# A change to a kernel

A Trainium2 kernel in raw Bass. Each change is traced through the code before it is run; then its result is given, and at the end why.

## The inputs

The reference program's inputs, by name, type and shape:

~~~text
L0_attn_x: float32 [2, 2048, 256]
L0_attn_Wqkv_w: float32 [768, 256]
L0_attn_Wqkv_b: float32 [768]
L0_attn_proj: float32 [24, 16]
L0_attn_out_w: float32 [256, 256]
L0_attn_out_b: float32 [256]
L0_ffn_cn_w1: float32 [256, 256]
L0_ffn_cn_b1: float32 [256]
L0_ffn_cn_w2: float32 [256, 128]
L0_ffn_cn_b2: float32 [128]
L0_ffn_cn_w3: float32 [128, 64]
L0_ffn_cn_b3: float32 [64]
L0_ffn_cn_w4: float32 [64, 1]
L0_ffn_cn_b4: float32 [1]
L0_ffn_gc_w1: float32 [256, 128]
L0_ffn_gc_b1: float32 [128]
L0_ffn_gc_w2: float32 [128, 64]
L0_ffn_gc_b2: float32 [64]
L0_ffn_gc_w3: float32 [64, 1]
L0_ffn_gc_b3: float32 [1]
L0_ffn_adaptive_range: float32 [1]
~~~

## The kernel

This version passes the check below. Parts that the changes do not touch are left out, as marked.

~~~python
from contextlib import ExitStack
from math import sqrt
import concourse.bass as bass
from concourse import mybir
ds = bass.ds
ALU = mybir.AluOpType
ACT = mybir.ActivationFunctionType
F32 = mybir.dt.float32
F16 = mybir.dt.float16
BF16 = mybir.dt.bfloat16
AX_X = mybir.AxisListType.X
P = 128
LN_EPS = 1e-5
FEATURE_EPS = 1e-4
MASKED = -30000.0
D1, D2, D3 = 256, 128, 64
PACKED = {}
for _name, _width in (("w1", 2 * D1), ("w2", 2 * D2), ("w3", D3), ("w4", 1), ("b1", 2), ("b2", 1), ("b3", 1), ("b4", 1),
                      ("g1", 2 * P), ("g2", D3), ("g3", 1), ("gb1", 1), ("gb2", 1), ("gb3", 1), ("rng", 1)):
# ... lines 20 to 26 stand in the diff
    NBLK = BATCH * SEQ // P
    BLK_B = SEQ // P
    HALVES = DM // P
    TILE = 512
    TILES_B = SEQ // TILE
    BLK_T = TILE // P
# ... lines 33 to 37 left out
    with ExitStack() as keep:
        def sb(name, shape, dt, scope=keep):
            return scope.enter_context(nc.sbuf_tensor(name, shape, dt))
        def psum(name, shape, scope, dt=F32):
# ... lines 42 to 46 left out
        ident = sb("ident", [P, P], F32)
# ... lines 48 to 94 left out
        def ffn(name, first, last, stage=None):
            TILES = BATCH * TILES_B
            assert CYCLES == 3 and TILES_B == 4 and BATCH == 2 and MCH == HALVES == 2
            HALF = TILE // 2
# ... lines 99 to 643 left out
        STRIP = 32
        PER_G = P // STRIP
        GROUPS = HEADS // PER_G
        HALF_HEADS = HEADS // 2
        SCALE = DH ** -0.5
        X_SCALE = sqrt(SCALE)
        FSCALE = 4096.0
        UNSCALE = 1.0 / (FSCALE * FSCALE)
        WSCALE = 64.0
        LOCAL_SHARE = 1.0 - SCALE
        assert DH == 16 and FEAT == 24 and GROUPS == 4 and PER_G == 4
        def first_ffn_and_attention():
            with ExitStack() as scope:
                w_v = [sb(f"w_v_{part}", [P, HALVES, DM], F16, scope) for part in ("high", "low")]
                w_qf = [sb(f"w_qf_{part}", [P, HALVES, HEADS * FEAT], F16, scope) for part in ("high", "low")]
                attn_kept = sb("attn_kept", [P, KEPT_COLS], F32, scope)
                w_o = attn_kept[:, 0:HALVES * DM].rearrange("p (k n) -> p k n", k=HALVES)
                b_v, b_o = attn_kept[:, 2 * DM:3 * DM], attn_kept[:, 3 * DM:4 * DM]
# ... lines 662 to 671 stand in the diff
                mask_q = sb("mask_q", [P, P], BF16, scope)
                triangles = sb("triangles", [P, 2, STRIP], BF16, scope)
# ... lines 674 to 681 stand in the diff
                    PARTS_TOKENS = NBLK * P
                    early_blocks = 5 * BLK_T
                    rows = sb("stage_rows", [P, STAGE_COLS], F32, outer)
                    wq_rows = rows[:, 0:HALVES * DM].rearrange("p (i c) -> p i c", i=HALVES)
                    wT = [rows[:, (1 + i) * HALVES * DM:(2 + i) * HALVES * DM].rearrange("p (k n) -> p k n", k=HALVES)
                          for i in range(3)]
# ... lines 688 to 700 stand in the diff
                    ones_sq = sb("ones_sq", [P, P], F32, outer)
                    strip_head = sb("strip_head", [P, PER_G], F32, outer)
                    split = sb("qk_split", [P, 2, 4, HALVES, TILE], F16, outer)
# ... lines 704 to 728 left out
                    def k32(n):
                        return stage["yz"][:, 0, n % 2, :, :]
                    def k_sq(n):
                        return stage["yz"][:, 1, n % 2, :, :]
                    def q32():
                        return stage["yz"][:, 2, 0, :, :]
                    def q_sq():
                        return stage["yz"][:, 2, 1, :, :]
                    def logs_of(n):
                        return (stage["yz"][:, 3, :, :, :] if n % 2 == 0 else stage["y_next"][:, 0:2, :, :])\
                            .rearrange("p a b q -> p (a b) q")
# ... lines 740 to 743 left out
                    def norm_bank():
                        return stage["ps4"][:, 1, :]
                    def log_bank(s):
                        return stage["ps2" if s % 2 == 0 else "ps3"][:, :]
# ... lines 748 to 752 left out
                    def on_sync(sp):
                        sp.dma_start(rows[:, :], attn_rows).then_inc(loaded, 16)
# ... lines 755 to 780 stand in the diff
                        nc.gpsimd.memset(ones_sq[:, :], 1.0).then_inc(blank, 1)
                        pool.wait_ge(blank, 1)
                        selected = [0]
                        def select(view, op, fill, base, pattern, mult):
                            selected[0] += 1
                            nc.gpsimd.affine_select(out=view, in_=view, compare_op=op, fill=fill, base=base,
# ... lines 787 to 794 stand in the diff
                        for r in range(PER_G):
                            strip_rows = slice(r * STRIP, (r + 1) * STRIP)
                            select(ident_strips[strip_rows, :, :], ALU.not_equal, 1.0, 0, [[0, PER_G], [-1, STRIP]], 1)
# ... lines 798 to 806 stand in the diff
                    def low_parts(pool):
                        for n in range(STAGES):
                            for ready, high, source, part in ((k_low_ready, k_high_ready, k32(n), 1), (q_low_ready, q_high_ready, q32(), 3)):
                                pool.wait_ge(high, n + 1)
# ... lines 811 to 831 left out
                    def weights_high(act):
# ... lines 833 to 835 left out
                        for k in range(HALVES):
                            act.wait_ge(feat_product, k + 1)
                            nc.scalar.activation(w_qf[0][:, k, :], stage["ps1"][:, k, 0:HEADS * FEAT], ACT.Copy,
                                                 scale=X_SCALE * WSCALE).then_inc(high_kept, 1)
                    def prepare(dve):
                        dve.wait_ge(loaded, 32)
# ... lines 842 to 857 stand in the diff
                            nc.vector.scalar_tensor_tensor(pair[1][:, :, :], src, scale, pair[0][:, :, :], ALU.mult, ALU.subtract)
                        for k in range(HALVES):
                            dve.wait_ge(high_kept, 3 + k + 1)
                            low = nc.vector.scalar_tensor_tensor(w_qf[1][:, k, :], stage["ps1"][:, k, 0:HEADS * FEAT],
# ... lines 862 to 867 left out
                    def on_tensor(pe):
# ... lines 869 to 890 left out
                        def logs(n):
                            pe.wait_ge(k_sq_ready, n + 1)
                            for i in range(HALVES):
                                for j, (left, right) in enumerate(((lift_k, k32(n)), (lift_sq, k_sq(n)))):
                                    for q in range(2):
# ... lines 896 to 901 left out
                                        if j == 1:
                                            m.then_inc(log_product, 1)
                        def norms(n):
# ... lines 905 to 912 stand in the diff
# ... lines 913 to 946 left out
                    def on_scalar(act):
                        def splits(n, which):
# ... lines 949 to 957 left out
                            if n >= 2:
                                act.wait_ge(split_stored[n % 2], 16 * 12 * (n // 2))
                            nc.scalar.activation(split[:, n % 2, part, :, :], source, ACT.Copy).then_inc(ready, 1)
                        def keep_logs(n):
# ... lines 962 to 971 stand in the diff
# ... lines 972 to 1000 left out
                    def x_lows(dve, n):
                        for pair in range(2):
                            dve.wait_ge(x_high_ready, 2 * n + pair + 1)
                            at = (n * BLK_T + 2 * pair) * P
                            nc.vector.tensor_tensor(x_low[:, :, at:at + 2 * P].rearrange("p h (j c) -> p h j c", j=2),
                                                    stage["ps_turn"][:, pair, :, :].rearrange("p j (h c) -> p h j c", h=HALVES),
                                                    x_high[:, :, at:at + 2 * P].rearrange("p h (j c) -> p h j c", j=2),
# ... lines 1008 to 1014 stand in the diff
# ... lines 1015 to 1076 left out
                def attention_blocks(outer):
                    RING = 4
                    LAST = NBLK - 1
                    ITEMS, ROWS, GS = 4, 2, 2
# ... lines 1081 to 1091 left out
                    def added_until(n):
                        return sum(adds_state(i) for i in range(n + 1))
# ... lines 1094 to 1101 left out
                    with ExitStack() as scope:
                        q_parts = [sb(f"q_{part}", [P, 3, GROUPS, P], F16, scope) for part in ("high", "low")]
# ... lines 1104 to 1106 left out
                        qf_tok = sb("qf_tok", [P, HEADS, FEAT], F32, scope)
                        qf_pad = sb("qf_pad", [P, HEADS, STRIP], F32, scope)
                        qf_max = sb("qf_max", [P, HEADS], F32, scope)
                        g_scale = sb("g_scale", [P, HEADS], F32, scope)
                        log_blk = sb("log_blk", [P, GROUPS, P], F32, scope)
# ... lines 1112 to 1117 left out
                        qf_parts = [sb(f"qf_{part}", [P, 2, GROUPS, P], F16, scope) for part in ("high", "low")]
                        qf_high, qf_low = qf_parts
                        neg_max = sb("neg_max", [P, GROUPS, PER_G], BF16, scope)
                        max_rows = sb("max_rows", [HEADS, P], BF16, scope)
# ... lines 1122 to 1136 left out
                        pairs = [psum(f"pair{i}", [P, 2, 512], scope) for i in range(3)]
# ... lines 1138 to 1144 stand in the diff
                        cleared = S("cleared")
                        qk_loaded = [S(f"qk_loaded{i}") for i in range(3)]
                        vq_product, v_ready, qf_ready = S("vq_product"), S("v_ready"), S("qf_ready")
                        qf_max_ready, qf_shifted, g_scale_ready = S("qf_max_ready"), S("qf_shifted"), S("g_scale_ready")
# ... lines 1149 to 1165 left out
                        def wait(eng, signal, count):
                            if count > 0:
                                eng.wait_ge(signal, count)
# ... lines 1169 to 1172 left out
                        with nc.Block() as block:
# ... lines 1174 to 1206 left out
                            def _(sp):
                                def load_queries_keys(n):
# ... lines 1209 to 1230 stand in the diff
                                            ends = dict(start=(k == 0 and i == 0), stop=(k == HALVES - 1 and i == 2))
                                            nc.tensor.matmul(dst[:, 0, 0:DM], x_part[:, k, n * P:(n + 1) * P], w_v[part][:, k, :],
                                                             **ends)
                                            m = nc.tensor.matmul(dst[:, 1, 0:HEADS * FEAT], x_part[:, k, n * P:(n + 1) * P],
                                                                 w_qf[part][:, k, :], **ends)
                                    m.then_inc(vq_product, 1)
# ... lines 1237 to 1247 left out
                                def query_scores(n, g):
                                    if g == 0:
                                        pe.wait_ge(qk_loaded[n % 3], 48 * (n // 3 + 1))
                                        wait(pe, p_ready, GROUPS * (n - 1))
# ... lines 1252 to 1257 stand in the diff
                                    dst = pairs[Q_PAIR[g]]
# ... lines 1259 to 1308 left out
                                def feature_scores(n, g):
                                    if g == 0:
                                        pe.wait_ge(qf_low_ready, n + 1)
# ... lines 1312 to 1321 stand in the diff
                                        pe.wait_ge(f_ready, GROUPS * n + 3)
                                    dst = pairs[F_PAIR[g]]
# ... lines 1324 to 1366 left out
                                def weighted_probs(n, half):
                                    pe.wait_ge(p_ready, GROUPS * n + 2 * half + 2)
                                    if half == 0:
                                        pe.wait_ge(v_ready, n + 1)
                                        wait(pe, local_kept, n)
# ... lines 1372 to 1378 stand in the diff
                                        pe.wait_ge(p_ready, GROUPS * n + 1)
                                    if g == 2:
                                        wait(pe, ctx_parts, 2 * n)
                                        pe.wait_ge(qs_max, GROUPS * min(n + 1, LAST) + 2)
                                    if g == 3:
                                        wait(pe, y_ready, n)
# ... lines 1385 to 1399 stand in the diff
                                        for gi in range(GS):
# ... lines 1401 to 1432 left out
                                for s in range(NBLK + 1):
# ... lines 1434 to 1439 stand in the diff
                                        feature_scores(before, 0)
# ... lines 1441 to 1445 left out
                                    if older >= 0:
# ... lines 1447 to 1454 stand in the diff
                                    if now:
                                        query_scores(s, 2)
# ... lines 1457 to 1476 stand in the diff
                                turn_sums(LAST, SUM_PAIR)
                                pe.wait_ge(f_ready, GROUPS * NBLK)
                                turn_context(LAST, TURN_PAIR)
# ... lines 1480 to 1492 stand in the diff
                                    act.wait_ge(log_loaded, 16 * (n + 1))
                                    for g in range(GROUPS):
                                        a = nc.scalar.activation(log_blk[:, g, :], log_blk[:, g, :], ACT.Exp,
                                                                 bias=neg_kmax[:, n:n + 1, g:g + 1].rearrange("p a b -> p (a b)"))
# ... lines 1497 to 1514 left out
                                def turned_features(n):
                                    act.wait_ge(turned, n + 1)
                                    dst = pairs[TURN_PAIR]
                                    wait(act, state_read, read_until(n - 2))
                                    wait(act, qf_low_ready, n - 1)
                                    nc.scalar.activation(flat(qf32[:, n % 2, :, :]), dst[:, 0, :], ACT.Copy)\
# ... lines 1521 to 1526 stand in the diff
                                        .then_inc(qf_high_ready, 1)
# ... lines 1528 to 1532 left out
                                def probabilities(n, g):
                                    act.wait_ge(ks_product, GROUPS * n + g + 1)
                                    wait(act, local_done, 2 * n - 1 + g // 2)
                                    src = pairs[K_PAIR[g]][:, :, :].rearrange("p b (g s q) -> p (b g) s q", s=2, q=P)
                                    if len(sides(n)) == 2:
                                        nc.scalar.activation(probs[:, g, :, :, :].rearrange("p h s q -> p (h s q)"),
                                                             src.rearrange("p h s q -> p (h s q)"), ACT.Exp)\
                                            .then_inc(p_ready, 1)
                                    else:
                                        nc.scalar.activation(probs[:, g, :, 0, :], src[:, :, 0, :], ACT.Exp)\
# ... lines 1543 to 1549 stand in the diff
                                    act.wait_ge(lift_arg_ready, n + 1)
                                    wait(act, norm_parts, 2 * (n - 2))
                                    nc.scalar.activation(lift_exp[:, n % 3, :], lift_arg[:, :], ACT.Exp)\
                                        .then_inc(lift_exp_ready, 1)
                                def keep_sums(n):
                                    act.wait_ge(local_done, 2 * (n + 1))
                                    wait(act, sums_turned, n)
# ... lines 1557 to 1592 stand in the diff
                                    src = pairs[VALUE_PAIR]
                                    dve.wait_ge(vq_product, n + 1)
                                    wait(dve, qf_pad_ready, n)
                                    nc.vector.scalar_tensor_tensor(
# ... lines 1597 to 1605 stand in the diff
                                                                   src[:, 0, 0:DM].rearrange("p (h d) -> p h d", d=DH), 1.0 / WSCALE,
# ... lines 1607 to 1612 stand in the diff
                                    nc.vector.tensor_tensor(g_scale[:, :], qf_max[:, :],
                                                            g_base[:, n:n + 1, :].rearrange("p a h -> p (a h)"), ALU.add)\
                                        .then_inc(g_scale_ready, 1)
                                def pad_features(n):
                                    dve.wait_ge(qf_exp_ready, n + 1)
                                    wait(dve, turned, n)
                                    nc.vector.tensor_scalar(qf_pad[:, :, 0:FEAT], qf_tok[:, :, :], FEATURE_EPS, FSCALE,
                                                            ALU.add, ALU.mult).then_inc(qf_pad_ready, 1)
                                def maximum(n, g):
                                    half, rows = divmod(g, 2)
                                    dve.wait_ge(qs_product, GROUPS * n + g + 1)
                                    if g == 0:
                                        wait(dve, max_turned, n)
                                        wait(dve, lift_arg_ready, n)
                                    width = P if len(sides(n)) == 1 else WINDOW
                                    nc.vector.tensor_reduce(
                                        neg_max[:, GS * half:GS * (half + 1), ROWS * rows:ROWS * (rows + 1)]
                                        .rearrange("p g b -> p b g"),
                                        pairs[Q_PAIR[g]][:, :, :].rearrange("p b (g k) -> p b g k", g=GS)[:, :, :, 0:width],
                                        AX_X, ALU.max, negate=True).then_inc(qs_max, 1)
                                def lift_argument(n):
                                    dve.wait_ge(qs_max, GROUPS * (n + 1))
                                    dve.wait_ge(g_scale_ready, n + 1)
                                    wait(dve, lift_exp_ready, n)
                                    nc.vector.scalar_tensor_tensor(lift_arg[:, :], flat(neg_max[:, :, :]), -1.0,
                                                                   g_scale[:, :], ALU.mult, ALU.subtract)\
                                        .then_inc(lift_arg_ready, 1)
# ... lines 1640 to 1704 left out
                                for s in range(NBLK + 1):
# ... lines 1706 to 1711 stand in the diff
                                        maximum(s, 1)
                                    if before >= 0:
                                        masked_features(before, 1)
# ... lines 1715 to 1735 stand in the diff
                                normalise(LAST, SUM_PAIR)
# ... lines 1737 to 1746 left out
    def chunks(w):
        return w.reshape(-1, P, w.shape[-1]).transpose(1, 0, 2).reshape(P, -1)
    def column(v, rows=P):
# ... lines 1750 to 1755 left out
    return np.ascontiguousarray(np.concatenate([parts[name] for name in PACKED], axis=1))
def pack_attention(inputs, np):
    wqkv, bqkv, proj, wout, bout = (np.asarray(inputs["L0_attn_" + n], dtype=np.float32)
                                    for n in ("Wqkv_w", "Wqkv_b", "proj", "out_w", "out_b"))
    dm = wqkv.shape[1]
    def chunks(w):
        return w.reshape(-1, P, w.shape[-1]).transpose(1, 0, 2).reshape(P, -1)
    heads = np.zeros((P, P // DH, FEAT), np.float32)
# ... lines 1764 to 1771 stand in the diff
    import numpy as _np
# ... lines 1773 to 1776 left out
    stage, kept = pack_attention(inputs, _np)
# ... lines 1778 to 1788 left out
~~~

## The check

Each version is built for the chip and then run in the instruction-level simulator with its race detector on. The run must end, and the outputs must be finite and agree with the reference within bounds. A version can fail by a data race, a semaphore race, a deadlock, NaN or inf, wrong values, a read of memory that it has not written, or a refusal by the build. The simulator fills memory that was never written with NaN and refuses most reads of bytes that still belong to an earlier tile.

## Change 1, to the kernel above

~~~diff
--- before.py
+++ after.py
@@ -20,7 +20,7 @@
     PACKED[_name] = (sum(w for _, w in PACKED.values()), _width)
 PACKED_COLS = sum(w for _, w in PACKED.values())
 HEADS, DH, FEAT = 16, 16, 24
-STAGE_COLS = 4 * 512 + 8 * FEAT + 4
+STAGE_COLS = 4 * 512 + 8 * FEAT + 128 + 6
 KEPT_COLS = 512 + 256 + 256
 def macaron_kernel(nc, x_in, attn_rows, attn_kept_in, ffn_packed, out):
     BATCH, SEQ, DM = x_in.shape
@@ -662,10 +662,10 @@
                 b_qf = sb("b_qf", [P, HEADS * FEAT], F32, scope)
                 x_parts = xn_ch[:, :, :].bitcast(F16)
                 x_high, x_low = x_parts[:, :, 0:NBLK * P], x_parts[:, :, NBLK * P:2 * NBLK * P]
-                k_dram = nc.dram_tensor("k_strips", (PER_G, 2, DH, GROUPS, NBLK * P), F16, kind="Internal").ap()
-                q_dram = [nc.dram_tensor(f"q_strips_{part}", (PER_G, 2, DH, GROUPS, NBLK * P), F16, kind="Internal").ap()
-                          for part in ("high", "low")]
-                log_k = nc.dram_tensor("log_k", (NBLK, P, GROUPS, P), F32, kind="Internal").ap()
+                STRIPS = (NBLK // BLK_T, PER_G, 2, DH, 2, HALVES, TILE)
+                k_dram = nc.dram_tensor("k_strips", STRIPS, F16, kind="Internal").ap()
+                q_dram = [nc.dram_tensor(f"q_strips_{part}", STRIPS, F16, kind="Internal").ap() for part in ("high", "low")]
+                log_k = nc.dram_tensor("log_k", (NBLK // BLK_T, P, GROUPS, TILE), F32, kind="Internal").ap()
                 neg_kmax = sb("neg_kmax", [P, NBLK, GROUPS], F32, scope)
                 g_base = sb("g_base", [P, NBLK, HEADS], F32, scope)
                 ident16 = sb("ident16", [P, P], BF16, scope)
@@ -674,8 +674,7 @@
                 ident_strips = sb("ident_strips", [P, PER_G, STRIP], BF16, scope)
                 stair_own_l = sb("stair_own_l", [P, P], BF16, scope)
                 stair_prev_l = sb("stair_prev_l", [P, P], BF16, scope)
-                stair_own_r = sb("stair_own_r", [P, HEADS, P], BF16, scope)
-                stair_prev_r = sb("stair_prev_r", [P, HEADS, P], BF16, scope)
+                stair_r = sb("stair_r", [P, HEADS, 2, P], BF16, scope)
                 gmask = sb("gmask", [P, 2, P], BF16, scope)
                 def projections(outer):
                     STAGES = NBLK // BLK_T
@@ -688,13 +687,15 @@
                     at = 4 * HALVES * DM
                     proj_bd = rows[:, at:at + HALF_HEADS * FEAT].rearrange("p (h m) -> p h m", m=FEAT)
                     at += HALF_HEADS * FEAT
-                    bq_col, bk_col = rows[:, at:at + HALVES], rows[:, at + HALVES:at + 2 * HALVES]
+                    bq_col, bq_strips, bk_strips = (rows[:, at + i * HALVES:at + (i + 1) * HALVES] for i in range(3))
+                    at += 3 * HALVES
+                    lift_rows = rows[:, at:at + P].rearrange("p (r m) -> p r m", m=STRIP)
                     w_q = [sb(f"w_q_{part}", [P, HALVES, DM], F16, outer) for part in ("high", "low")]
                     w_k = [sb(f"w_k_{part}", [P, HALVES, DM], F16, outer) for part in ("high", "low")]
                     bq_rep = sb("bq_rep", [P, HALVES, P], F32, outer)
                     bq_scaled = sb("bq_scaled", [P, HALVES], F32, outer)
                     unscale = sb("unscale", [P, 1], F32, outer)
-                    halve = sb("halve", [P, HALF_HEADS, STRIP], F32, outer)
+                    head_ones = sb("head_ones", [P, 2, PER_G], F32, outer)
                     head_sum = sb("head_sum", [P, HALF_HEADS], F32, outer)
                     lift_k = sb("lift_k", [P, PER_G, STRIP], F32, outer)
                     lift_sq = sb("lift_sq", [P, PER_G, STRIP], F32, outer)
@@ -755,26 +756,25 @@
                         sp.dma_start(attn_kept[:, :], attn_kept_in).then_inc(loaded, 16)
                     def stores(sp):
                         for n in range(STAGES):
-                            tokens = slice(n * TILE, (n + 1) * TILE)
                             jobs = ((k_high_ready, 0, k_dram, (0,)), (k_low_ready, 1, k_dram, (1,)),
                                     (q_high_ready, 2, q_dram[0], (0, 1)), (q_low_ready, 3, q_dram[1], (0, 1)))
                             for ready, part, dst, dups in jobs:
                                 sp.wait_ge(ready, n + 1)
                                 for dup in dups:
                                     for q in range(2):
-                                        sp.dma_start(dst[:, dup, :, q::2, tokens], split[q * P // 2:(q + 1) * P // 2, n % 2, part, :, :])\
-                                            .then_inc(split_stored[n % 2], 16)
+                                        sp.dma_start(dst[n, :, dup, :, q, :, :].rearrange("r d i t -> d r (i t)"),
+                                                     split[q * P // 2:(q + 1) * P // 2, n % 2, part, :, :]
+                                                     .rearrange("p i t -> p (i t)")).then_inc(split_stored[n % 2], 16)
                             sp.wait_ge(log_kept, (n + 1) * GROUPS)
-                            sp.dma_start(log_k[n * BLK_T:(n + 1) * BLK_T, :, :, :].rearrange("a p g q -> p g a q"),
-                                         logs_of(n).rearrange("p g (a q) -> p g a q", q=P)).then_inc(log_stored[n % 2], 16)
+                            sp.dma_start(log_k[n, :, :, :], logs_of(n)).then_inc(log_stored[n % 2], 16)
                         for par in range(2):
                             sp.wait_ge(split_stored[par], 16 * 12 * (STAGES // 2))
                             sp.wait_ge(log_stored[par], 16 * (STAGES // 2))
                     def on_gpsimd(pool):
                         zero = [(ident16[:, :], 0.0), (mask_q[:, :], 0.0), (triangles[:, :, :], 0.0), (ident_strips[:, :, :], 0.0),
                                 (stair_own_l[:, :], 1.0), (stair_prev_l[:, :], 1.0),
-                                (stair_own_r[:, :, :], 0.0), (stair_prev_r[:, :, :], 0.0), (gmask[:, 0, :], LOCAL_SHARE),
-                                (gmask[:, 1, :], 1.0), (halve[:, :, :], -SCALE / 2), (strip_head[:, :], 0.0),
+                                (stair_r[:, :, :, :], 0.0), (gmask[:, 0, :], LOCAL_SHARE),
+                                (gmask[:, 1, :], 1.0), (strip_head[:, :], 0.0),
                                 (row_max[:, :], 0.0), (unscale[:, :], 1.0 / WSCALE)]
                         for view, value in zero:
                             nc.gpsimd.memset(view, value)
@@ -787,8 +787,6 @@
                                                     pattern=pattern, channel_multiplier=mult)\
                                 .then_inc(drawn, 1)
                             pool.wait_ge(drawn, selected[0])
-                        select(halve[:, :, :], ALU.is_ge, 0.0, 0, [[-DH, HALF_HEADS], [0, STRIP]], 1)
-                        select(halve[:, :, :], ALU.is_ge, 0.0, DH - 1, [[DH, HALF_HEADS], [0, STRIP]], -1)
                         select(strip_head[:, :], ALU.not_equal, 1.0, 0, [[-STRIP, PER_G]], 1)
                         select(ident16[:, :], ALU.not_equal, 1.0, 0, [[-1, P]], 1)
                         select(mask_q[:, :], ALU.is_ge, MASKED, 0, [[-1, P]], 1)
@@ -798,9 +796,9 @@
                             select(triangles[strip_rows, 0, :], ALU.is_ge, MASKED, 0, [[1, STRIP]], -1)
                             select(triangles[strip_rows, 1, :], ALU.is_ge, MASKED, 0, [[-1, STRIP]], 1)
                         select(stair_own_l[:, :], ALU.is_ge, 0.0, 0, [[1, P]], -1)
-                        select(stair_prev_l[:, :], ALU.is_ge, 0.0, 0, [[-1, P]], 1)
-                        select(stair_own_r[:, :, :], ALU.not_equal, MASKED, -1, [[0, HEADS], [-1, P]], 1)
-                        select(stair_prev_r[:, :, :], ALU.not_equal, MASKED, 1, [[0, HEADS], [-1, P]], 1)
+                        select(stair_prev_l[:, :], ALU.is_ge, 0.0, P - 1, [[-1, P]], -1)
+                        select(stair_r[:, :, 0, :], ALU.not_equal, MASKED, -1, [[0, HEADS], [-1, P]], 1)
+                        select(stair_r[:, :, 1, :], ALU.not_equal, MASKED, -P, [[0, HEADS], [1, P]], 1)
                         select(gmask[:, 0, :], ALU.is_ge, 0.0, 0, [[1, P]], -1)
                         select(gmask[:, 1, :], ALU.is_gt, LOCAL_SHARE, 0, [[1, P]], -1)
                         nc.gpsimd.memset(ident16[0:1, 0:1], 1.0).then_inc(tables, 1)
@@ -842,16 +840,18 @@
                         dve.wait_ge(tables, 1)
                         nc.vector.tensor_copy(bq_rep[:, :, :], bq_col.unsqueeze(2).broadcast_to([P, HALVES, P]))\
                             .then_inc(prepared, 1)
-                        nc.vector.tensor_scalar(bq_scaled[:, :], bq_col, SCALE, None, ALU.mult)
-                        nc.vector.tensor_scalar(head_sum[:, :], halve[:, :, 0:1].rearrange("p h a -> p (h a)"), 1.0 / (SCALE * SCALE),
+                        nc.vector.tensor_scalar(bq_scaled[:, :], bq_strips, SCALE, None, ALU.mult)
+                        nc.vector.tensor_reduce(head_ones[:, :, :], ident.rearrange("p (q d r) -> p q r d", q=2, d=DH),
+                                                AX_X, ALU.add).then_inc(prepared, 1)
+                        dve.wait_ge(prepared, 2)
+                        nc.vector.tensor_scalar(head_sum[:, :], head_ones[:, :, :].rearrange("p q r -> p (q r)"), -0.5 / SCALE,
                                                 None, ALU.mult)
+                        nc.vector.tensor_scalar(lift_k[:, :, :], lift_rows, X_SCALE, None, ALU.mult)
                         for q in range(2):
-                            own, mine = slice(q * P // 2, (q + 1) * P // 2), slice(q * PER_G, (q + 1) * PER_G)
-                            nc.vector.tensor_scalar(lift_k[own, :, 0:FEAT], proj_bd[own, mine, :], X_SCALE, None, ALU.mult)
-                            nc.vector.tensor_scalar(lift_k[own, :, FEAT:STRIP],
-                                                    proj_bd[own, mine, 0:1].broadcast_to([P // 2, PER_G, STRIP - FEAT]),
-                                                    X_SCALE, None, ALU.mult)
-                            nc.vector.tensor_copy(lift_sq[own, :, :], halve[own, mine, :])
+                            own = slice(q * P // 2, (q + 1) * P // 2)
+                            nc.vector.tensor_scalar(lift_sq[own, :, :],
+                                                    head_ones[own, q:q + 1, :].rearrange("p a r -> p (a r)").unsqueeze(2)
+                                                    .broadcast_to([P // 2, PER_G, STRIP]), -SCALE / 2, None, ALU.mult)
                     def weights_low(dve):
                         for i, (pair, src, scale) in enumerate(zip((w_q, w_k, w_v), wT, SCALES)):
                             dve.wait_ge(high_kept, i + 1)
@@ -905,8 +905,9 @@
                             pe.wait_ge(q_sq_ready, n + 1)
                             for j in range(BLK_T):
                                 for i in range(HALVES):
-                                    at = (n * BLK_T + j) * HEADS + i * HALF_HEADS
-                                    m = nc.tensor.matmul(norm_bank()[:, at:at + HALF_HEADS], q_sq()[:, i, j * P:(j + 1) * P],
+                                    at = (n * BLK_T + j) * HEADS
+                                    heads = norm_bank()[:, at:at + HEADS].rearrange("p (q i r) -> p q i r", q=2, i=HALVES)
+                                    m = nc.tensor.matmul(heads[:, :, i, :], q_sq()[:, i, j * P:(j + 1) * P],
                                                          head_sum[:, :], start=True, stop=True)
                             m.then_inc(norm_product, 1)
                         pe.wait_ge(weights_done, 2)
@@ -962,10 +963,11 @@
                             if n >= 2:
                                 act.wait_ge(log_stored[n % 2], 16 * (n // 2))
                                 act.wait_ge(log_max, n - 1)
-                            for g in range(GROUPS):
-                                s = GROUPS * n + g
-                                act.wait_ge(log_product, s + 1)
-                                nc.scalar.activation(logs_of(n)[:, g, :], log_bank(s), ACT.Copy).then_inc(log_kept, 1)
+                            for i in range(HALVES):
+                                for q in range(2):
+                                    s = GROUPS * n + 2 * i + q
+                                    act.wait_ge(log_product, s + 1)
+                                    nc.scalar.activation(logs_of(n)[:, 2 * q + i, :], log_bank(s), ACT.Copy).then_inc(log_kept, 1)
                         for n in range(STAGES + 1):
                             if n < STAGES:
                                 splits(n, 0)
@@ -1008,7 +1010,7 @@
                                                     ALU.subtract).then_inc(x_low_ready, 1)
                     def on_vector(dve):
                         def keep(n, which):
-                            target, bias = ((k32(n), bk_col), (q32(), bq_scaled[:, :]))[which]
+                            target, bias = ((k32(n), bk_strips), (q32(), bq_scaled[:, :]))[which]
                             if which == 0:
                                 count(dve, log_product, GROUPS * (n - 1))
                                 count(dve, k_sq_ready, n - 1)
@@ -1138,7 +1140,7 @@
                         ps_local = psum("ps_local", [P, GROUPS * P], scope)
                         ps_global = psum("ps_global", [P, GROUPS * P], scope)
                         Q_PAIR, K_PAIR, F_PAIR = (0, 0, 2, 2), (1, 1, 0, 0), (2, 2, 1, 1)
-                        SUM_PAIR, VALUE_PAIR, OUT_PAIR, TURN_PAIR, MAX_PAIR = 0, 1, 0, 1, 2
+                        SUM_PAIR, VALUE_PAIR, OUT_PAIR, TURN_PAIR, MAX_PAIR = 0, 2, 0, 1, 2
                         PASSES = ((0, x_high), (1, x_high), (0, x_low))
                         def S(name):
                             return sem("a_" + name, scope)
@@ -1209,22 +1211,32 @@
                                     if n > LAST:
                                         return
                                     wait(sp, ks_product, GROUPS * (n - 2))
-                                    tokens = slice(n * P, (n + 1) * P)
+                                    tile, tokens = n // BLK_T, slice(n % BLK_T * P, (n % BLK_T + 1) * P)
                                     for dst, src in ((k_mix[:, :, n % RING, :], k_dram), (q_high[:, n % 3, :, :], q_dram[0]),
                                                      (q_low[:, n % 3, :, :], q_dram[1])):
-                                        sp.dma_start(dst, src[:, :, :, :, tokens].rearrange("r s d g q -> (r s d) g q"))\
+                                        sp.dma_start(dst, src[tile, :, :, :, :, :, tokens].rearrange("r s d q i t -> (r s d) (q i) t"))\
                                             .then_inc(qk_loaded[n % 3], 16)
-                                load_queries_keys(0)
-                                load_queries_keys(1)
+                                def load_logs(n):
+                                    if n > LAST:
+                                        return
+                                    wait(sp, kf32_ready, n)
+                                    tile, tokens = n // BLK_T, slice(n % BLK_T * P, (n % BLK_T + 1) * P)
+                                    sp.dma_start(log_blk[:, :, :], log_k[tile, :, :, tokens]).then_inc(log_loaded, 16)
+                                for n in range(2):
+                                    load_logs(n)
+                                    load_queries_keys(n)
                                 for n in range(NBLK):
+                                    sp.wait_ge(max_rows_ready, n + 1)
+                                    sp.dma_start(stair_r[0:1, :, :, :], max_rows[:, :].unsqueeze(1).broadcast_to([HEADS, 2, P]))\
+                                        .then_inc(max_placed, 16)
                                     load_queries_keys(n + 2)
-                                    sp.wait_ge(max_rows_ready, n + 1)
-                                    sp.dma_start(stair_own_r[0:1, :, :], max_rows[:, :]).then_inc(max_placed, 16)
-                                    sp.dma_start(stair_prev_r[P - 1:P, :, :], max_rows[:, :]).then_inc(max_placed, 16)
+                                    load_logs(n + 2)
+                                sp.wait_ge(log_loaded, 16 * NBLK)
                             @block.tensor
                             def _(pe):
                                 def values(n):
-                                    wait(pe, p_ready, GROUPS * (n - 1) + 2)
+                                    wait(pe, max_rows_ready, n)
+                                    wait(pe, state_ready, added_until(n - 3))
                                     dst = pairs[VALUE_PAIR]
                                     for k in range(HALVES):
                                         for i, (part, x_part) in enumerate(PASSES):
@@ -1252,6 +1264,7 @@
                                     if g == 1:
                                         pe.wait_ge(qs_max, GROUPS * n + 1)
                                     if g == 2:
+                                        pe.wait_ge(v_ready, n + 1)
                                         wait(pe, f_ready, GROUPS * (n - 1) + 2)
                                     if g == 3:
                                         pe.wait_ge(qs_max, GROUPS * n + 3)
@@ -1312,10 +1325,10 @@
                                         pe.wait_ge(kf_low_ready, n + 1)
                                         pe.wait_ge(max_rows_ready, n + 1)
                                         wait(pe, state_ready, added_until(n - 2))
+                                        pe.wait_ge(v_ready, min(n + 2, NBLK))
                                     if g == 1:
                                         pe.wait_ge(f_ready, GROUPS * n + 1)
                                     if g == 2:
-                                        pe.wait_ge(v_ready, min(n + 2, NBLK))
                                         pe.wait_ge(p_ready, GROUPS * n + 2)
                                     if g == 3:
                                         pe.wait_ge(kf_tok_ready, min(n + 2, NBLK))
@@ -1372,7 +1385,7 @@
                                     weighted(n, half, ps_local, probs, local_done, False)
                                 def key_scores(n, g):
                                     if g == 0:
-                                        pe.wait_ge(max_placed, 32 * (n + 1))
+                                        pe.wait_ge(max_placed, 16 * (n + 1))
                                         pe.wait_ge(kf_tok_ready, n + 1)
                                         wait(pe, f_ready, GROUPS * n)
                                     if g == 1:
@@ -1385,15 +1398,14 @@
                                         pe.wait_ge(p_ready, GROUPS * n + 3)
                                     dst = pairs[K_PAIR[g]]
                                     half, rows = divmod(g, 2)
-                                    stairs = ((stair_own_l, stair_own_r), (stair_prev_l, stair_prev_r))
+                                    stairs = (stair_own_l, stair_prev_l)
+                                    steps = stair_r[:, :, :, :].rearrange("p (g r) s q -> p g r s q", r=PER_G)
                                     last_side = sides(n)[-1]
                                     for bank in range(ROWS):
                                         for side in sides(n):
-                                            left, right = stairs[side]
-                                            steps = right[:, :, :].rearrange("p (g r) q -> p g r q", r=PER_G)
                                             nc.tensor.matmul(
                                                 dst[:, bank, :].rearrange("p (g s q) -> p g s q", s=2, q=P)[:, :, side, :],
-                                                left[:, :], steps[:, GS * half:GS * (half + 1), ROWS * rows + bank, :],
+                                                stairs[side][:, :], steps[:, GS * half:GS * (half + 1), ROWS * rows + bank, side, :],
                                                 start=(side == 0), stop=False)
                                     for side in sides(n):
                                         at = (n - side) % RING
@@ -1434,6 +1446,7 @@
                                     now, before, older = s <= LAST, s - 1, s - 2
                                     if now:
                                         query_scores(s, 0)
+                                        values(s)
                                     if before >= 0:
                                         state_part(before)
                                         key_scores(before, 0)
@@ -1447,8 +1460,6 @@
                                         pe.wait_ge(qs_max, GROUPS * min(s, LAST) + 2)
                                         wait(pe, p_ready, GROUPS * before if s > LAST else 0)
                                         turn_sums(older, SUM_PAIR)
-                                    if now:
-                                        values(s)
                                     if before >= 0:
                                         weighted_probs(before, 0)
                                         weighted_features(before, 0)
@@ -1457,20 +1468,20 @@
                                     if before >= 0:
                                         key_scores(before, 2)
                                         feature_scores(before, 2)
+                                    if now:
+                                        query_scores(s, 3)
                                     if older >= 0:
                                         pe.wait_ge(p_ready, GROUPS * before + 3)
                                         turn_context(older, OUT_PAIR)
-                                    if older >= 0:
                                         output_product(older, OUT_PAIR)
                                     if now:
                                         turn_features(s)
-                                        query_scores(s, 3)
                                     if before >= 0:
                                         key_scores(before, 3)
-                                        feature_scores(before, 3)
                                     if now:
                                         maxima_state(s)
                                     if before >= 0:
+                                        feature_scores(before, 3)
                                         weighted_probs(before, 1)
                                         weighted_features(before, 1)
                                 pe.wait_ge(p_ready, GROUPS * NBLK)
@@ -1480,13 +1491,6 @@
                                 output_product(LAST, TURN_PAIR)
                             @block.scalar
                             def _(act):
-                                def load_logs(n):
-                                    if n > LAST:
-                                        return
-                                    wait(act, kf32_ready, n)
-                                    act.dma_start(log_blk[:, :, :],
-                                                  log_k[n:n + 1, :, :, :].rearrange("a p g q -> (a p) g q"))\
-                                        .then_inc(log_loaded, 16)
                                 def key_exponentials(n):
                                     if n > LAST:
                                         return
@@ -1521,6 +1525,7 @@
                                         .then_inc(qf32_ready, 1)
                                     wait(act, inc_product, added_until(n - 3))
                                     nc.scalar.activation(kf_tok[:, n % 3, :], dst[:, 1, :], ACT.Copy).then_inc(kf_tok_ready, 1)
+                                def high_features(n):
                                     act.wait_ge(qf32_ready, n + 1)
                                     wait(act, f_product, GROUPS * (n - 1))
                                     nc.scalar.activation(qf_high[:, n % 2, :, :], qf32[:, n % 2, :, :], ACT.Copy)\
@@ -1543,7 +1548,7 @@
                                             .then_inc(p_ready, 1)
                                 def place_maxima(n):
                                     act.wait_ge(max_turned, n + 1)
-                                    wait(act, max_placed, 32 * n)
+                                    wait(act, max_placed, 16 * n)
                                     nc.scalar.activation(max_rows[:, :], pairs[MAX_PAIR][:, 1, :].bitcast(BF16)[0:HEADS, 0:P],
                                                          ACT.Copy).then_inc(max_rows_ready, 1)
                                 def lift(n):
@@ -1557,36 +1562,33 @@
                                     nc.scalar.activation(sums[:, 0, :], ps_local[:, :], ACT.Copy).then_inc(local_kept, 1)
                                     act.wait_ge(global_done, 2 * (n + 1))
                                     nc.scalar.activation(sums[:, 1, :], ps_global[:, :], ACT.Copy).then_inc(global_kept, 1)
-                                load_logs(0)
                                 key_exponentials(0)
                                 high_key_features(0)
-                                load_logs(1)
                                 for s in range(NBLK + 1):
                                     now, before, older = s <= LAST, s - 1, s - 2
                                     if before >= 0:
                                         probabilities(before, 0)
-                                        probabilities(before, 1)
                                     if now:
                                         feature_exponentials(s)
                                     if before >= 0:
+                                        probabilities(before, 1)
                                         probabilities(before, 2)
                                     if older >= 0:
                                         context_turned(older, OUT_PAIR)
                                     if now:
                                         turned_features(s)
+                                        place_maxima(s)
                                     if before >= 0:
                                         probabilities(before, 3)
                                     if now:
-                                        place_maxima(s)
+                                        high_features(s)
                                         lift(s)
                                     if before >= 0:
                                         keep_sums(before)
                                     if now:
                                         key_exponentials(s + 1)
                                         high_key_features(s + 1)
-                                        load_logs(s + 2)
                                 context_turned(LAST, TURN_PAIR)
-                                act.wait_ge(log_loaded, 16 * NBLK)
                             @block.vector
                             def _(dve):
                                 def values(n):
@@ -1597,9 +1599,6 @@
                                         qf_tok[:, :, :], src[:, 1, 0:HEADS * FEAT].rearrange("p (h m) -> p h m", m=FEAT),
                                         1.0 / WSCALE, b_qf[:, :].rearrange("p (h m) -> p h m", m=FEAT), ALU.mult, ALU.add)\
                                         .then_inc(qf_ready, 1)
-                                    dve.wait_ge(qf_ready, n + 1)
-                                    wait(dve, qf_shifted, n)
-                                    nc.vector.tensor_reduce(qf_max[:, :], qf_tok[:, :, :], AX_X, ALU.max).then_inc(qf_max_ready, 1)
                                     wait(dve, local_done, 2 * (n - 2))
                                     wait(dve, global_done, 2 * (n - 2))
                                     nc.vector.scalar_tensor_tensor(v_ext[:, n % RING, :, 0:DH],
@@ -1607,6 +1606,9 @@
                                                                    b_v.rearrange("p (h d) -> p h d", d=DH),
                                                                    ALU.mult, ALU.add)\
                                         .then_inc(v_ready, 1)
+                                    dve.wait_ge(qf_ready, n + 1)
+                                    wait(dve, qf_shifted, n)
+                                    nc.vector.tensor_reduce(qf_max[:, :], qf_tok[:, :, :], AX_X, ALU.max).then_inc(qf_max_ready, 1)
                                 def query_scale(n):
                                     dve.wait_ge(qf_max_ready, n + 1)
                                     wait(dve, lift_arg_ready, n)
@@ -1706,6 +1708,7 @@
                                     now, before, older = s <= LAST, s - 1, s - 2
                                     if now:
                                         maximum(s, 0)
+                                        values(s)
                                     if before >= 0:
                                         masked_features(before, 0)
                                     if now:
@@ -1715,21 +1718,20 @@
                                     if older >= 0:
                                         normalise(older, SUM_PAIR)
                                     if now:
-                                        values(s)
                                         maximum(s, 2)
                                         query_scale(s)
+                                        pad_features(s)
                                     if before >= 0:
                                         masked_features(before, 2)
                                     if now:
-                                        pad_features(s)
+                                        maximum(s, 3)
                                     if older >= 0:
                                         add_output(older, OUT_PAIR)
                                     if now:
-                                        maximum(s, 3)
+                                        lift_argument(s)
                                     if before >= 0:
                                         masked_features(before, 3)
                                     if now:
-                                        lift_argument(s)
                                         add_state(s)
                                     if older >= 0:
                                         statistics(older)
@@ -1764,8 +1766,15 @@
     for j in range(P // DH):
         heads[j * DH:(j + 1) * DH, j, :] = proj.T
     w = [wqkv[i * dm:(i + 1) * dm] for i in range(3)]
-    stage = [chunks(w[0])] + [chunks(part.T) for part in w] + [heads.reshape(P, -1), bqkv[0:dm].reshape(-1, P).T,
-                                                                bqkv[dm:2 * dm].reshape(-1, P).T]
+    i, q, d, r = np.meshgrid(range(2), range(2), range(DH), range(4), indexing="ij")
+    strips = (DH * (4 * (2 * q + i) + r) + d).reshape(-1)
+    lift = np.zeros((2, DH, 4, 4, 32), np.float32)
+    for r in range(4):
+        lift[:, :, r, r, 0:FEAT] = proj.T
+        lift[:, :, r, r, FEAT:] = proj.T[:, 0:1]
+    stage = [chunks(w[0]), chunks(w[0][strips].T), chunks(w[1][strips].T), chunks(w[2].T), heads.reshape(P, -1),
+             bqkv[0:dm].reshape(-1, P).T, bqkv[0:dm][strips].reshape(-1, P).T, bqkv[dm:2 * dm][strips].reshape(-1, P).T,
+             lift.reshape(P, -1)]
     kept = [chunks(wout.T), np.broadcast_to(bqkv[2 * dm:], (P, dm)), np.broadcast_to(bout, (P, dm))]
     return [np.ascontiguousarray(np.concatenate(parts, axis=1)) for parts in (stage, kept)]
 def kernel(**inputs):
~~~

### Trace

1. Hunks in order.
- `STAGE_COLS` grows by 130.
- The DRAM scratch tensors `k_dram`, `q_dram` and `log_k` become tile-major.
- `stair_own_r` and `stair_prev_r` become `stair_r` [P,16,2,P].
- `rows` gains `bq_strips`, `bk_strips` and `lift_rows`. `halve` becomes `head_ones`.
- The stores are reshaped, and the stair selects and `prepare` are rewritten.
- Norm outputs are strided, log groups become `2 * q + i`, and `keep` uses strip biases.
- `VALUE_PAIR` goes 1→2.
- `load_logs` moves from ACT to SP, and there is one `max_placed` DMA per block (16, not 32).
- PE `values(s)` moves early, `query_scores(s, 3)` moves up, and `feature_scores(before, 3)` goes after `maxima_state`.
- ACT and DVE are reordered, and `high_features` is split out of `turned_features`.
- `pack_attention` permutes the weights.

2. Widths. 4·512 = 2048; heads add 192, giving 2240; three bias pairs give 2246; lift adds 128, giving 2374. `STAGE_COLS` = 2048+192+134 = 2374. The host list has the same order. `rows` gains 520 bytes, `halve` gives back 1024 and `head_ones` takes 32, so SBUF shrinks.

3. Is the permutation consistent? Row i·128+q·64+d·4+r holds head 4(2q+i)+r, element d. The store takes partitions q·64..+63 as (d r) into `dst[n, :, dup, :, q, :, :]` rearranged `d r (i t)`, which is the same order. The load merges `(r s d) (q i) t`, giving group 2q+i and strip r. Full-extent neighbours make those merges legal. `keep_logs` walks s = 4n+2i+q in the order PE increments `log_product`, and writes slot 2q+i. Biases use the same index. `wq_rows` and `bq_col` stay natural for the feature product, as does v.

4. `prepare`. The reduce over d of `ident` gives 1 where p's q and r match. `head_sum` is −0.5/SCALE; the old value was (−SCALE/2)/SCALE², which is equal. `lift_sq` is −SCALE/2 over all 32 columns, as before. The Trainium skill states that a VectorE read after a VectorE write needs a semaphore; `dve.wait_ge(prepared, 2)` supplies it. `prepared` ≥ 1 can only be met by the `bq_rep` copy, which is first in VectorE's strict FIFO. The lines that build `ident` are left out; it is a kept constant, and `tables` is waited before this read. `ident.rearrange` is called on the tensor without a slice, unlike its neighbours; rearranging a tensor directly is a described form.

5. Norms. The matmul output `heads[:, :, i, :]` is [P,2,4] against 8 moving columns, so 8 elements on each side. Each matmul is start and stop, so clearing bank bits harms no neighbour: the data stay.

6. Stairs. Own: the left keeps p ≤ m, the right is MASKED at c = p−1, so m > c is masked, and row 0 is all ones. Prev: the left keeps p ≤ 127−m, the right is MASKED at p+c = 128, so p = 128−c ≤ 127−m means m < c. The old pair gave m ≤ c−1, the same. Row 0 of the new left is all ones, so maxima may sit on partition 0 for both sides. The DMA moves [16,2,128] into [1,16,2,128]: 4096 elements, and only the source repeats.

7. Can that DMA overwrite row 0 while `key_scores(s-1, 3)` reads it? It waits for `max_rows_ready`, after `max_turned`, from `maxima_state(s)`, issued after `key_scores(before, 3)`. The skill says matmuls complete in program order, so the reads are over. `place_maxima` waits `16 * n` before reusing `max_rows`, and key scores wait `16 * (n + 1)`.

8. Pair 2. Order on PE in trip s: values(s), features(before,0) and (before,1), query 2 and 3, `maxima_state(s)`. values(s) waits `max_rows_ready` s and `state_ready` added_until(s−3), the same two reads that `feature_scores(s-1, 0)` waits for. That call now also waits `v_ready` min(n+2, NBLK) = s+1, so both value banks are evacuated: `qf_ready` precedes `v_ready` on the FIFO VectorE. At s=0 no feature call runs; `query_scores(0, 2)` waits `v_ready` 1. At s=NBLK the min gives NBLK. Query 2 waits `f_ready` 4(n−1)+2, and query 3 waits `qs_max` 4n+3. The body of `state_part` is left out, so its banks are not claimed.

9. Pair 1. Without values it carries key 0, key 1, feature 2, `turn_features`, feature 3. Key 1 waits p_ready 4n+1, feature 2 waits 4n+2, feature 3 waits `f_ready` 4n+3 and `kf_tok_ready` n+2, and the next key 0 waits `f_ready` 4n. The waits inside `turn_features` are left out, but its place after feature 2 is unchanged.

10. Pair 0. key 2, then `turn_context` after p_ready 4·before+3, then key 3 after `y_ready` n. Query 0 of the next trip waits p_ready over all of before. These close.

11. Deadlock, middle trip s=5. PE query 3 needs maximum(5,2), which VectorE issues before `masked_features(4, 2)`. maximum(5,3) comes before `add_output(3)`, and PE issues query 3 before `output_product(3)`. `pad_features(5)` needs ACT's `feature_exponentials(5)`, which follows `probabilities(4, 0)` and needs the early values(5). ACT's `place_maxima(5)` precedes `probabilities(4, 3)`; PE key 3 needs only p_ready 19 and y_ready 4, then `maxima_state(5)` runs. `masked_features(4, 3)` follows `lift_argument(5)`, whose inputs come earlier. No cycle appears in the printed lines; the GpSimd order and the waits in `maxima_state` are left out.

12. SP. `load_logs(1)` waits `kf32_ready` 1 before `load_queries_keys(1)`; block 0's queries are already issued. In trip n, `load_logs(n + 2)` waits `kf32_ready` n+2, from ACT's tail of trip n, whose logs were issued a trip earlier; the placement for n is issued before it. Query loads wait `ks_product` 4n, freeing slot (n−1)%3. `log_loaded` has one DMA in flight, since `kf32_ready` follows the previous load.

13. `high_features` waits `qf32_ready` n+1 and `f_product` 4(n−1), the same waits as before. qf_max is rewritten only after `qf_shifted` n, and `v_ext` still waits the two done counts.

14. Weighing: every followed change closes. The riskiest new access is values in pair 2, closed by `wait(pe, max_rows_ready, n)`, the state wait, and `pe.wait_ge(v_ready, min(n + 2, NBLK))`. What remains is a cycle through unseen GpSimd order, or a builder objection to a new view. The forecast is a pass.

Verdict before the run: it passes the check (chance of passing: 77 in 100).

### Result

The version passed the check. It also gave the right result on a Trainium2 chip.

## Why change 1 passed

A near version failed with a data race:

~~~text
PsumBankConflict: PSUM bank conflict (core 0): DVE READ(pair2) and the earlier PE WRITE(pair2) both use PSUM bank 4, partitions 0-31, and nothing orders them: the earlier instruction is PE instruction #776 and engine DVE is only synchronized with PE instructions through #769.
Prior Instruction I-3913 :  PE Matmult out=[dt.float32@pair2_set:[[1024, 128], [256, 2], [1, 128]]] in=[dt.bfloat16@mask_q_set:[[128, 128], [0, 2], [1, 128]], dt.bfloat16@ident16_set:[[128, 128], [1, 128]]] start_tensor_calc=True stop_tensor_calc=False tile_size=(128, 128) tile_position=(0, 0) 
[cut]
~~~

From that version to this one:

~~~diff
--- before.py
+++ after.py
@@ -1265,4 +1265,5 @@
                                         pe.wait_ge(qs_max, GROUPS * n + 1)
                                     if g == 2:
+                                        pe.wait_ge(v_ready, n + 1)
                                         wait(pe, f_ready, GROUPS * (n - 1) + 2)
                                     if g == 3:
~~~

The weakest place is pair 2 in the first trip. `VALUE_PAIR` is now 2, so `values(s)` writes the pair that `Q_PAIR` gives to query groups 2 and 3. From trip 1 on, `feature_scores(before, 0)` comes between them and waits `pe.wait_ge(v_ready, min(n + 2, NBLK))`, that is s+1. In trip 0 no feature call runs, and the `f_ready` count of `query_scores(0, 2)` is 4·(−1)+2 = −2, which `wait` skips. The `qs_max` wait of group 1 is met by `maximum(0, 0)`, which VectorE issues before its `values(0)`. Only the line `pe.wait_ge(v_ready, n + 1)` then holds the query matmul behind VectorE's reads.

The near version lacks that line alone. Its message names a PE write to pair2 with `mask_q` and `ident16`, a query-score mask matmul (#776), against a VectorE read ordered only through #769. The read is not named; it is likely the value read in VectorE's `values(0)`. The rule is the PSUM page's: two engines must not touch one bank and quadrant at once; the message applies it to bank 4, partitions 0-31. In the kernel before the change, values used pair 1, so this overlap did not arise.

The trace in hindsight. The forecast was right. Step 8 decided it: "At s=0 no feature call runs; `query_scores(0, 2)` waits `v_ready` 1", the exact line whose removal fails. Step 14 lists the values waits and the `v_ready` minimum as closing pair 2, leaving out that query wait, though step 8 had it. 

Steps 4, 8, 9 and 11 met left-out lines: where `ident` is built, the body of `state_part`, the waits in `turn_features`, and the GpSimd order with `maxima_state`. The pass settles these doubts for the check; the right result on the chip was also obtained.

To carry over. When a matmul result moves to a PSUM pair that other work shares, check the first trip separately: a wait that sits in a call skipped there, or one whose count is not yet positive, orders nothing.
